# A change to a kernel

A Trainium2 kernel in raw Bass for eight cores. Each change is traced through the code before it is run; then its result is given, and at the end why.

## The inputs

The reference program's inputs, by name, type and shape, before any split over the cores:

~~~text
L0_attn_x: float32 [4, 2048, 256]
L0_attn_mask: bool [512, 512]
L0_attn_Wq: float32 [256, 256]
L0_attn_bq: float32 [256]
L0_attn_Wk: float32 [256, 256]
L0_attn_bk: float32 [256]
L0_attn_Wv: float32 [256, 256]
L0_attn_bv: float32 [256]
L0_attn_Wo: float32 [256, 256]
L0_attn_bo: float32 [256]
L0_ffn_w_gate: float32 [704, 256]
L0_ffn_w_up: float32 [704, 256]
L0_ffn_w_down: float32 [256, 704]
L0_c: float32 [4, 256]
L0_wmod: float32 [256, 1536]
~~~

## The kernel

This version passes the check below. Parts that the changes do not touch are left out, as marked.

~~~python
from contextlib import ExitStack
import concourse.bass as bass
from concourse import mybir
ALU = mybir.AluOpType
ACT = mybir.ActivationFunctionType
F32 = mybir.dt.float32
F32R = mybir.dt.float32r
AX_X = mybir.AxisListType.X
CORES = 8
P = 128
D = 256
COLUMNS = 17
DC = D // P
HEADS, DH = 16, 16
HPC = HEADS // DC
RG = 4
RW = P // RG
SETS = HEADS // RG
VE = DH + 1
FF = 704
FC = (FF + P - 1) // P
FL = FF - (FC - 1) * P
BLK = 16
SEQ = 2048
PAST = SEQ // 2 // P
OWN = SEQ // 2 // P
TILES = PAST + OWN
GT = 4
GW = GT * P
GROUPS = TILES // GT
LN_EPS = 1e-5
ATT_EPS = 1e-6
SIX = 1.0 / 6.0
TINY = 1e-12
ROUND_K = float(2 ** 22 - 4)
ROUND_C = float(2 ** 22 + 4)
TIE = 1.0 + 2.0 ** -22
HALF = FF // 2
UNITS = FC + 2 * DC
FFN_SLOT = TILES
FFN_LEAD = 4
GAIN_SLOT = 5
LAST_SLOT = FFN_SLOT + OWN + 3
SCALE_IN, DIVIDE_IN, ROUND_IN, FINISH_IN = ({k + lag: [k] for k in range(FC)} for lag in range(-1, 3))
# ... lines 45 to 47 left out
ABS_IN = dict(ROUND_IN)
WEIGHT_JOBS_IN = {4: [("gu", 0, 0, 0)], 5: [("gu", 0, 1, 0), ("gu", 0, 0, 1)], 6: [("gu", 0, 1, 1)], 7: [("gu", 1, 0, 0)],
                  8: [("gu", 1, 1, 0)], 9: [("gu", 1, 0, 1), ("gu", 1, 1, 1)], 11: [("wd", 0)], 13: [("wd", 1)], 14: [("wd", 2)]}
STATS_IN, NORM_IN = {0: 2, 1: 3}, {3: 2, 6: 3}
WARM_UP = 18
WEIGHT_JOBS = [job for s in sorted(WEIGHT_JOBS_IN) for job in WEIGHT_JOBS_IN[s]]
GU_JOBS = sum(job[0] == "gu" for job in WEIGHT_JOBS)
WD_JOBS = len(WEIGHT_JOBS) - GU_JOBS
def blocks(ap):
    return ap.rearrange("p (n b) -> p n b", b=BLK)
def per_block(ap, n):
    return ap.unsqueeze(2).broadcast_to([ap.shape[0], n, BLK])
def is_own(t):
    return PAST <= t < TILES
NO_JOBS = [[], [], [], []]
def front_jobs(s):
    g = s // GT + 1
    if g >= GROUPS:
        return None, NO_JOBS
    jobs = [[], [], ["xT0", "xT1"], []], [["q0"], [], ["q1", "k0"], ["k1"]], [["v0"], [], ["v1", "kt0"], ["kt1"]]
    return g, {1: jobs[0], 2: jobs[1] if g * GT >= PAST else NO_JOBS, 3: jobs[2] if g * GT >= PAST else NO_JOBS}.get(s % GT, NO_JOBS)
def work_banks():
    bank, turn = {}, 0
# ... lines 71 to 89 left out
def adaln_block(nc, x_first, x_own, columns, kv_bias, rows_in, wqkvT, woT_in, w_gate, w_up, w_down, wmod, out):
    x_tiles = (x_first.rearrange("(s p) d -> p s d", p=P), x_own.rearrange("(s p) d -> p s d", p=P))
    out_tiles = out.rearrange("(s p) d -> p s d", p=P)
    JOBS, BANK = work_banks()
    with ExitStack() as ctx:
        prep = ExitStack()
        def sb(name, shape, dtype=F32, stack=ctx):
            return stack.enter_context(nc.sbuf_tensor(name, shape, dtype))
        def sem(name):
            return ctx.enter_context(nc.semaphore(name))
        X = sb("X", [P, OWN, D])
# ... lines 101 to 104 left out
        ident = sb("ident", [P, P])
# ... lines 106 to 114 left out
        mod_f = sb("mod_f", [P, 4])
        causal = sb("causal", [P, P])
        minus_one = sb("minus_one", [P, 1])
        bnst, mv = sb("bnst", [P, GT, 6]), sb("mv", [P, GROUPS, GT, 2])
        var_eps, rstd, nmr = (sb(n, [P, GROUPS, GT]) for n in ("var_eps", "rstd", "nmr"))
        xn = sb("xn", [P, GT, D])
        hT = sb("hT", [P, 2, DC, GW])
        hqTH, hqTL = (sb(n, [P, 2, FC, P], F32R) for n in ("hqTH", "hqTL"))
        ex = sb("ex", [P, 2, GW])
        ek = sb("ek", [P, 2, D])
        phiT = sb("phiT", [P, 2, 4, GW])
        q_one = sb("q_one", [P, 2, DC, 2, P])
        ktok = sb("ktok", [P, 2, GT, D])
        vext = sb("vext", [P, 2, GT, HEADS, VE])
        sT = sb("sT", [P, 2, HEADS, P])
        state = sb("state", [P, 2, SETS, RG, RW])
        numT_sb = sb("numT_sb", [P, SETS, P])
        den, rden = sb("den", [P, HEADS]), sb("rden", [P, HEADS])
        merged = sb("merged", [P, 2, D])
        mergedT = sb("mergedT", [P, 2, DC, P])
        bnst1, mv1 = sb("bnst1", [P, 2, 6]), sb("mv1", [P, 2, 2])
        var_eps1 = sb("var_eps1", [P, 2])
        x_past = phiT[:].rearrange("p a c n -> p (a c n)")[:, 0:PAST * D].rearrange("p (t d) -> p t d", d=D)
        raw_gu = sb("raw_gu", [P, 2 * FC, D], stack=prep)
        raw_d = sb("raw_d", [P, DC, FF], stack=prep)
        wmod_sb = sb("wmod_sb", [P, DC, 6 * D], stack=prep)
        wo_raw = sb("wo_raw", [P, DC, D], stack=prep)
        siluT = sb("siluT", [P, DC], stack=prep)
        silu_rep = sb("silu_rep", [P, DC, P], stack=prep)
        brow = sb("brow", [2, 2 * D], stack=prep)
        ones, onesR = sb("ones", [2, P], stack=prep), sb("onesR", [2, P], F32R, prep)
# ... lines 146 to 155 left out
        NX, NH = D // BLK, FF // BLK
        FA = FC // 2
# ... lines 158 to 164 left out
        banks = ctx.enter_context(nc.psum_tensor("banks", [P, 8, 512], F32))
        score = banks[:, 0:4].rearrange("p b (h n) -> p b h n", n=P)
        numT = banks[:, 4, :].rearrange("p (j n) -> p j n", j=SETS)
        numer = banks[:, 4, :].rearrange("p (h e) -> p h e", e=RW)
        state_sum = banks[:, 5, 0:HEADS * VE].rearrange("p (c h e) -> p c h e", c=DC, e=VE)
        gu_ps = [banks[:, 3 * p:3 * p + 3].rearrange("p b n -> p (b n)") for p in range(2)]
        xT_ps = [banks[:, 3 * p, 0:D].rearrange("p (c n) -> p c n", c=DC) for p in range(2)]
        hTb_ps = [banks[:, 3 * p + 1, 0:(FC - FA) * P] for p in range(2)]
        hTa_ps, y_ps = banks[:, 6, 0:FA * P], banks[:, 7, 0:D]
        ha_ps = [gu_ps[p][:, 1024 - FA * P:1024 - FA * P + FF] for p in range(2)]
        in_x = [sem(f"in_x{g}") for g in range(GROUPS)]
        in_small, in_bias, in_rows, in_kv, in_q, in_wo, in_d = (
            sem(n) for n in ("in_small", "in_bias", "in_rows", "in_kv", "in_q", "in_wo", "in_d"))
        in_gu = [sem("in_gate"), sem("in_up")]
        in_mod = [sem(f"in_mod{j}") for j in range(2)]
        names = """consts zeroed silu_ready bqk_ready onecol_ready mod_full mod_ready kvb_ready
            kvbH_ready kvb_step kvb_parts_ready gain_full gain_step gain_ready rows_full rows_ready gabo_step gabo_ready
            wo_ready absmax_ready scale_ready nsc_ready rcp_ready v_ready a_ready s_ready q_ready wq_ready
            weights_full weightsH_ready guL_ready wdL_ready""".split()
        W = {n: sem("w_" + n) for n in names}
        names = """bn_ready stats_ready ve_ready rstd_ready nmr_ready xn_ready xT_ready hT_ready
            kvproj_ready vpast_ready kpast_ready qk_ready negative_ready exp_ready phi_ready q_one_ready
            v_full vext_ready kt_ready ktok_ready score_ready maskA_ready copyB_ready maskB_ready
            padded numT_ready numTsb_ready numer_ready den_ready rden_ready merged_ready kv_ready state_ready mT_ready mergedT_ready y_ready xg_ready
            x1_ready bn1_ready mv1_ready var1_ready rstd1_ready nmr1_ready""".split()
        S = {n: sem("att_" + n) for n in names}
        names = """xn xc h2 xmax xsc xnsc xr xv xa xs xqn xq xT xTH xTL gu sg h hmax hsc hnsc hr hv ha hs hqn hq hTa hTb
            hqTHa hqTHb hqTLa hqTLb y out pad""".split()
        F = {n: sem("f_" + n + "_ready") for n in names}
        stored = sem("stored")
        def after(engine, semaphore, count):
            if count > 0:
                engine.wait_ge(semaphore, count)
        units = [raw_gu[:, 2 * u:2 * u + 2, :].rearrange("p j d -> p (j d)") for u in range(FC)]
        units += [raw_d[:, r, HALF * n:HALF * n + HALF] for n in range(2) for r in range(DC)]
        width = [u.shape[1] for u in units]
        def weight_parts(job):
            if job[0] == "wd":
                k = 2 * job[1]
                if k + 2 < FC:
                    return "wd", [(P, 0, k), (P, D, k + 1)]
                return "wd", [(P, 0, k), (FL, D, k + 1)]
            _, m, kc, part = job
            w = 512 if part == 0 else FF - 512
            return "gu", (kc, m * FF + 512 * part, w)
        def last_of_part(n):
            return max([m + 1 for m in range(n) if WEIGHT_JOBS[m][3] == WEIGHT_JOBS[n][3]], default=0)
        def phi_of(t):
            return phiT[:, (t // GT) % 2, :, (t % GT) * P:(t % GT + 1) * P]
        def work(*job):
            return banks[:, BANK[job], :]
        def x_of(t):
            return X[:, t - PAST, :] if t >= PAST else x_past[:, t, :]
        QK = ("q0", "q1", "k0", "k1")
        def pieces(T):
            return ((0, FA * P), (FA * P, FF)) if T in (0, OWN - 1) else ((0, FF),)
        def made(T, piece=None):
            if T < 0:
                return 0
            return sum(len(pieces(t)) for t in range(T)) + (len(pieces(T)) if piece is None else piece + 1)
        block = ctx.enter_context(nc.Block())
        @block.sync
        def _(sp):
            def load_x(g):
                half, at = divmod(GT * g, PAST)
                target = (x_past, X)[half]
                sp.dma_start(target[:, at:at + GT, :], x_tiles[half][:, at:at + GT, :]).then_inc(in_x[g], 16)
            def load_gu(m, w):
                sp.dma_start(raw_gu[:, FC * m:FC * m + FC - 1, :],
                             w[0:(FC - 1) * P, :].rearrange("(j p) d -> p j d", p=P)).then_inc(in_gu[m], 16)
                sp.dma_start(raw_gu[0:FL, FC * m + FC - 1, :], w[(FC - 1) * P:FF, :]).then_inc(in_gu[m], 16)
# ... lines 236 to 248 left out
            for T in range(OWN):
                sp.wait_ge(F["out"], T + 1)
                sp.dma_start(out_tiles[:, T, :], X[:, T, :]).then_inc(stored, 16)
            sp.wait_ge(stored, 16 * OWN)
        @block.gpsimd
        def _(pool):
            def constants():
                for m in range(2):
                    nc.gpsimd.memset(raw_gu[FL:P, FC * m + FC - 1, :], 0.0).then_inc(W["zeroed"], 1)
                pool.wait_ge(W["zeroed"], 2)
                nc.gpsimd.memset(ident[:], 0.0).then_inc(W["consts"], 1)
                nc.gpsimd.memset(causal[:], 1.0).then_inc(W["consts"], 1)
                nc.gpsimd.memset(mhalf[:], -0.5).then_inc(W["consts"], 1)
                nc.gpsimd.memset(ones[:], 1.0).then_inc(W["consts"], 1)
                nc.gpsimd.memset(minus_one[:], -1.0).then_inc(W["consts"], 1)
                nc.gpsimd.memset(state[:].rearrange("p a j r e -> p (a j r e)"), 0.0).then_inc(S["padded"], 1)
                pool.wait_ge(W["consts"], 5)
                nc.gpsimd.affine_select(out=ident[:], in_=ident[:], compare_op=ALU.not_equal, fill=1.0,
                                        base=0, pattern=[[-1, P]], channel_multiplier=1).then_inc(W["consts"], 1)
                nc.gpsimd.affine_select(out=causal[:], in_=causal[:], compare_op=ALU.is_ge, fill=0.0,
                                        base=0, pattern=[[1, P]], channel_multiplier=-1).then_inc(W["consts"], 1)
            def front_rstd(g):
                pool.wait_ge(S["ve_ready"], g + 1)
                nc.gpsimd.tensor_tensor(rstd[:, g], var_eps[:, g], mhalf[:], ALU.pow).then_inc(S["rstd_ready"], 1)
            def fp4_divide(k):
                n = width[k] // BLK
                pool.wait_ge(W["rcp_ready"], k + 1)
                after(pool, W["q_ready"], k - 1)
                nc.gpsimd.tensor_tensor(blocks(qv[:, k % 2, 0:width[k]]), blocks(units[k]),
                                        per_block(rcp[:, k, 0:n], n), ALU.mult).then_inc(W["v_ready"], 1)
            def fp4_scale(k):
                n = width[k] // BLK
                pool.wait_ge(W["absmax_ready"], k + 1)
                nc.gpsimd.tensor_scalar(nsc[:, k, 0:n], amax[:, k, 0:n], -SIX, -TINY, ALU.mult, ALU.min).then_inc(W["nsc_ready"], 1)
                if k >= FC:
                    r = (k - FC) % DC
# ... lines 285 to 292 left out
            def weights_low(job):
                n = WEIGHT_JOBS.index(job)
                kc, lo, w = weight_parts(job)[1]
                pool.wait_ge(W["weightsH_ready"], n + 1)
                nc.gpsimd.tensor_tensor(guL[:, kc, lo:lo + w], gu_whole[:, lo % FF:lo % FF + w], guH[:, kc, lo:lo + w],
                                        ALU.subtract).then_inc(W["guL_ready"], 1)
            def output_weights():
                pool.wait_ge(in_wo, 16)
                pool.wait_ge(in_rows, 16)
                pool.wait_ge(W["gabo_step"], 3)
                nc.gpsimd.tensor_tensor(woT[:], wo_raw[:], ga_row[:].unsqueeze(1).broadcast_to([P, DC, D]),
                                        ALU.mult).then_inc(W["wo_ready"], 1)
                nc.gpsimd.tensor_tensor(gabo[:], bo_row, ga_row[:], ALU.mult).then_inc(W["gabo_ready"], 1)
            def attention(s):
                if is_own(s):
                    u = s - PAST
                    b = sT[:, u % 2, HPC:HEADS]
                    pool.wait_ge(S["copyB_ready"], u + 1)
                    nc.gpsimd.affine_select(out=b, in_=b, compare_op=ALU.is_ge, fill=0.0, base=0,
                                            pattern=[[0, HPC], [1, P]], channel_multiplier=-1).then_inc(S["maskB_ready"], 1)
                if is_own(s - 3) and (s - 3) % 2:
                    n, two = (s - 3 - PAST) // 2 + 1, slice(s - 4 - PAST, s - 2 - PAST)
                    pool.wait_ge(S["var1_ready"], n)
                    nc.gpsimd.tensor_tensor(rstd1[:, two], var_eps1[:], mhalf[:, 0:2], ALU.pow).then_inc(S["rstd1_ready"], 1)
            def feed_forward(T):
                def there(ahead):
                    return 0 <= T + ahead < OWN
                if there(2):
                    x, t = T % 2, (T + 2) % 4
                    nc.gpsimd.tensor_scalar(xnsc[:, t, :], xmax[:, t, :], -SIX, -TINY, ALU.mult, ALU.min).then_inc(F["xnsc"], 1)
                    pool.wait_ge(F["xqn"], T + 3)
                    after(pool, F["xT"], T + 1)
# ... lines 325 to 333 left out
                if there(-1):
                    p, t = (T - 1) % 2, (T - 1) % 4
                    if T == 1:
                        nc.gpsimd.memset(ha[:, :, FF:FC * P], 0.0).then_inc(F["pad"], 1)
                    nc.gpsimd.tensor_scalar(hnsc[:, t, :], hmax[:, t, :], -SIX, -TINY, ALU.mult, ALU.min).then_inc(F["hnsc"], 1)
                    pool.wait_ge(F["hnsc"], T)
                    for n, (lo, hi) in enumerate(pieces(T - 1)):
# ... lines 341 to 344 left out
                if there(4):
                    x = T % 2
                    pool.wait_ge(F["xn"], T + 5)
                    nc.gpsimd.tensor_tensor(xc[:, x, :], f_xn[:, x, :], cb_row[:], ALU.mult).then_inc(F["xc"], 1)
                    pool.wait_ge(F["xc"], T + 5)
                    nc.gpsimd.tensor_tensor(h2[:, T % 4, :], xc[:, x, :], sb_row[:], ALU.add).then_inc(F["h2"], 1)
                if there(0):
                    for n, (lo, hi) in enumerate(pieces(T)):
# ... lines 353 to 360 left out
            for s in range(-1, LAST_SLOT):
# ... lines 362 to 374 left out
                if is_own(s - 1):
                    pool.wait_ge(S["xn_ready"], (s - 1) // GT * GT + GT)
                    pool.wait_ge(W["gabo_ready"], 1)
                    nc.gpsimd.tensor_tensor(x_of(s - 1), x_of(s - 1), gabo[:], ALU.add).then_inc(S["xg_ready"], 1)
                if s >= FFN_SLOT - FFN_LEAD:
                    if s == FFN_SLOT - FFN_LEAD:
# ... lines 381 to 387 left out
        def _(act):
            def loads():
                act.dma_start(small[:], columns).then_inc(in_small, 16)
                act.dma_start(brow[:], kv_bias).then_inc(in_bias, 16)
            def condition():
                act.wait_ge(in_small, 16)
                nc.scalar.activation(siluT[:], cT, ACT.Silu).then_inc(W["silu_ready"], 1)
                nc.scalar.activation(silu_rep[:], cT.unsqueeze(2).broadcast_to([P, DC, P]), ACT.Silu).then_inc(W["silu_ready"], 1)
            def biases_high():
                act.wait_ge(W["kvb_ready"], 1)
                act.wait_ge(W["consts"], 5)
                nc.scalar.activation(kvbH[:], brow[:], ACT.Copy)
                nc.scalar.activation(onesR[:], ones[:], ACT.Copy).then_inc(W["kvbH_ready"], 1)
            def rows(n):
                act.wait_ge(W["rows_full"], n + 1)
                b = work("rows", n)
                if n == 0:
                    nc.scalar.activation(ga_row[:], b[:, 0:D], ACT.Copy)
                    nc.scalar.activation(sb_row[:], b[:, D:2 * D], ACT.Copy).then_inc(W["rows_ready"], 1)
                else:
                    nc.scalar.activation(cb_row[:], b[:, 0:D], ACT.Copy, bias=1.0).then_inc(W["rows_ready"], 1)
            def fp4_abs(k):
                act.wait_ge(W["v_ready"], k + 1)
                after(act, W["wq_ready"], k - 1)
                nc.scalar.activation(qa[:, k % 2, 0:width[k]], qv[:, k % 2, 0:width[k]], ACT.Abs,
                                     scale=ROUND_K).then_inc(W["a_ready"], 1)
# ... lines 414 to 427 left out
            def norm(g):
                act.wait_ge(S["nmr_ready"], g)
                act.wait_ge(in_x[g], 16)
                after(act, S["xT_ready"], 2 * g)
                for k in range(GT):
                    nc.scalar.activation(xn[:, k, :], x_of(GT * g + k), ACT.Identity, scale=rstd[:, g, k:k + 1],
                                         bias=nmr[:, g, k:k + 1]).then_inc(S["xn_ready"], 1)
            def modulate(g, ch):
                act.wait_ge(S["xT_ready"], 2 * g + ch + 1)
                if g == 0:
                    act.wait_ge(W["mod_ready"], 1)
                if g >= 2:
                    act.wait_ge(S["kvproj_ready"], GT * (g - 1))
                nc.scalar.activation(hT[:, g % 2, ch, :], work("front", g, f"xT{ch}"), ACT.Identity,
                                     scale=mod_f[:, 2 + ch:3 + ch], bias=mod_f[:, ch:ch + 1]).then_inc(S["hT_ready"], 1)
            def past_values(t):
                par, k = (t // GT) % 2, t % GT
                b = work("kv", t)
                act.wait_ge(S["kvproj_ready"], t + 1)
                after(act, S["kpast_ready"], t - 1)
                nc.scalar.activation(ek[:, t % 2, :], b[:, 0:D], ACT.Exp, bias=minus_one[:, 0:1])
                nc.scalar.activation(vext[:, par, k, :, 0:DH], b[:, D:2 * D].rearrange("p (h e) -> p h e", e=DH), ACT.Identity,
                                     scale=flag).then_inc(S["vpast_ready"], 1)
            def negative(g, j):
                n = 4 * (g - PAST // GT)
                act.wait_ge(S["qk_ready"], n + j + 1)
                if n + j == 0:
                    act.wait_ge(W["bqk_ready"], 1)
                after(act, S["phi_ready"], n - 1 + j)
                nc.scalar.activation(ex[:, j % 2, :], work("front", g, QK[j]), ACT.Relu,
                                     scale=-1.0, bias=bqkn[:, j:j + 1]).then_inc(S["negative_ready"], 1)
            def exponential(g, j):
                act.wait_ge(S["negative_ready"], 4 * (g - PAST // GT) + j + 1)
                nc.scalar.activation(ex[:, j % 2, :], ex[:, j % 2, :], ACT.Exp, scale=-1.0).then_inc(S["exp_ready"], 1)
            def queries_by_parity(t):
                u = t - PAST
                act.wait_ge(S["phi_ready"], 4 * (u // GT) + 4)
                after(act, S["score_ready"], u - 1)
                for e in range(2):
                    last = nc.scalar.activation(q_one[:, u % 2, :, e, :], phi_of(t)[:, 0:2, :], ACT.Identity, scale=parity[:, e:e + 1])
                last.then_inc(S["q_one_ready"], 1)
            def keys(g, j):
                act.wait_ge(S["kt_ready"], 2 * (g - PAST // GT) + j + 1)
                nc.scalar.activation(ktok[:, g % 2, 2 * j:2 * j + 2, :],
                                     work("front", g, f"kt{j}").rearrange("p (t d) -> p t d", t=2),
                                     ACT.Copy).then_inc(S["ktok_ready"], 1)
            def attention(s):
# ... lines 475 to 484 left out
                if is_own(s):
                    u = s - PAST
                    act.wait_ge(S["score_ready"], u + 1)
                    nc.scalar.activation(sT[:, u % 2, HPC:HEADS].rearrange("p h n -> p (h n)"),
                                         banks[:, 2:4].rearrange("p b n -> p (b n)"), ACT.Copy).then_inc(S["copyB_ready"], 1)
                if "q0" in jobs:
                    exponential(g, 0)
                if is_own(s - 2):
                    u = s - 2 - PAST
                    act.wait_ge(S["mT_ready"], u + 1)
                    nc.scalar.activation(mergedT[:, u % 2].rearrange("p c n -> p (c n)"), work("mT", s - 2)[:, 0:D],
                                         ACT.Copy).then_inc(S["mergedT_ready"], 1)
                if is_own(s - 1):
                    u = s - 1 - PAST
                    act.wait_ge(S["numT_ready"], u + 1)
                    after(act, S["numer_ready"], u)
                    nc.scalar.activation(numT_sb[:], numT, ACT.Copy).then_inc(S["numTsb_ready"], 1)
                if "xT0" in jobs:
                    modulate(g, 0)
# ... lines 504 to 512 left out
                def there(ahead):
                    return 0 <= T + ahead < OWN
# ... lines 515 to 567 left out
        def _(pe):
            emptied = [None] * 8
            def take(bank, until):
                if emptied[bank] is not None:
                    pe.wait_ge(*emptied[bank])
                emptied[bank] = until
                return banks[:, bank, :]
            def mod_columns(b, chunks):
                for n, j in enumerate(chunks):
                    for kc in range(DC):
                        last = nc.tensor.matmul(b[:, n:n + 1], wmod_sb[:, kc, j * P:(j + 1) * P], siluT[:, kc:kc + 1],
                                                start=(kc == 0), stop=(kc == DC - 1))
                return last
# ... lines 581 to 619 left out
            def past_projection(t):
# ... lines 621 to 629 left out
                if t == 0:
                    pe.wait_ge(W["kvb_parts_ready"], 1)
                nc.tensor.matmul(b, onesR[:], kvb_parts[:], start=False, stop=True).then_inc(S["kvproj_ready"], 1)
            def front(g, job):
                bank, o = BANK[("front", g, job)], g - PAST // GT
                if job in ("xT0", "xT1"):
                    ch = int(job[2])
                    b = take(bank, (S["hT_ready"], 2 * g + (ch + 1 if g else DC)))
                    if g == 0:
                        pe.wait_ge(W["consts"], 7)
                    for k in range(GT):
                        pe.wait_ge(S["xn_ready"], GT * g + k + 1)
                        last = nc.tensor.transpose(b[:, k * P:(k + 1) * P], xn[:, k, ch * P:(ch + 1) * P], ident[:])
                    last.then_inc(S["xT_ready"], 1)
                elif job in QK:
                    j = QK.index(job)
                    b = take(bank, (S["phi_ready"], 4 * o + j + 1))
                    if j == 0:
                        pe.wait_ge(S["hT_ready"], 2 * g + 2)
                        pe.wait_ge(in_q, 16)
                    for kc in range(DC):
                        last = nc.tensor.matmul(b, wqkv[:, kc, j * P:(j + 1) * P], hT[:, g % 2, kc, :],
                                                start=(kc == 0), stop=(kc == DC - 1))
                    last.then_inc(S["qk_ready"], 1)
                elif job in ("v0", "v1"):
                    j = int(job[1])
                    b = take(bank, (S["vext_ready"], 2 * o + j + 1))
                    for k in range(2):
                        tok = slice((2 * j + k) * P, (2 * j + k + 1) * P)
                        for kc in range(DC):
                            last = nc.tensor.matmul(b[:, k * D:(k + 1) * D], hT[:, g % 2, kc, tok], wqkv[:, kc, 2 * D:3 * D],
                                                    start=(kc == 0), stop=(kc == DC - 1))
                    last.then_inc(S["v_full"], 1)
                else:
                    j = int(job[2])
                    b = take(bank, (S["ktok_ready"], 2 * o + j + 1))
                    pe.wait_ge(S["phi_ready"], 4 * o + 4)
                    for k in range(2):
                        for ch in range(DC):
                            last = nc.tensor.transpose(b[:, k * D + ch * P:k * D + (ch + 1) * P],
                                                       phiT[:, g % 2, 2 + ch, (2 * j + k) * P:(2 * j + k + 1) * P], ident[:])
                    last.then_inc(S["kt_ready"], 1)
            def scores(t):
                for ch in range(DC):
                    for r in range(RG):
                        rows = slice(32 * r, 32 * r + 32)
                        last = nc.tensor.matmul(score[:, r, 2 * ch:2 * ch + 2, :].rearrange("p h n -> p (h n)"),
                                                phi_of(t)[rows, 2 + ch, :], q_one[rows, (t - PAST) % 2, ch].rearrange("p e n -> p (e n)"))
                last.then_inc(S["score_ready"], 1)
            def numerators(t):
                u, par, k = t - PAST, (t // GT) % 2, t % GT
                pe.wait_ge(S["state_ready"], u + 1)
                if k == 0:
                    pe.wait_ge(S["vext_ready"], 2 * (u // GT) + 2)
                after(pe, S["merged_ready"], u)
                for j in range(SETS):
                    nc.tensor.matmul(numT[:, j, :], state[:, u % 2, j].rearrange("p r e -> p (r e)"),
                                     phiT[:, par, j * RG // HPC, k * P:(k + 1) * P],
                                     start=(j == 0), stop=False, skip_group_check=True)
                pe.wait_ge(S["maskA_ready"], u + 1)
                for at in range(HEADS):
                    if at == HPC:
                        pe.wait_ge(S["maskB_ready"], u + 1)
                    head = HPC * (at // 2 % 2) + 2 * (at // 4) + at % 2
                    j, r = divmod(head, RG)
                    last = nc.tensor.matmul(numT[RW * r:RW * r + VE, j, :], vext[:, par, k, head, :], sT[:, u % 2, at, :],
                                            start=False, stop=(at == HEADS - 1), skip_group_check=True)
                last.then_inc(S["numT_ready"], 1)
            def numerators_by_token(t):
                u = t - PAST
                b = banks[:, 4, :]
                pe.wait_ge(S["numTsb_ready"], u + 1)
                for j in range(SETS):
                    last = nc.tensor.transpose(b[:, j * P:(j + 1) * P], numT_sb[:, j, :], ident[:])
                last.then_inc(S["numer_ready"], 1)
            def add_state(t):
                par, k = (t // GT) % 2, t % GT
                if t < PAST:
                    pe.wait_ge(S["kpast_ready"], t + 1)
                    if t == 0:
                        pe.wait_ge(W["onecol_ready"], 1)
                elif k == 0:
                    pe.wait_ge(S["vext_ready"], 2 * (t // GT - PAST // GT) + 2)
                    pe.wait_ge(S["ktok_ready"], 2 * (t // GT - PAST // GT) + 2)
                for ch in range(DC):
                    last = nc.tensor.matmul(state_sum[:, ch].rearrange("p h e -> p (h e)"), ktok[:, par, k, ch * P:(ch + 1) * P],
                                            vext[:, par, k, HPC * ch:HPC * (ch + 1), :].rearrange("p h e -> p (h e)"),
                                            start=(t == 0 and ch == 0), stop=(t == TILES - 2 and ch == DC - 1), skip_group_check=True)
                last.then_inc(S["kv_ready"], 1)
            def attention(s):
                g, jobs = front_jobs(s)
                own = is_own(s)
                if own:
                    u = s - PAST
                    for bank in (0, 1):
                        take(bank, (S["maskA_ready"], u + 1))
                    for bank in (2, 3):
                        take(bank, (S["copyB_ready"], u + 1))
                    pe.wait_ge(S["q_one_ready"], u + 1)
                    scores(s)
# ... lines 730 to 733 left out
                if is_own(s - 2):
                    u2 = s - 2 - PAST
                    b = take(BANK[("mT", s - 2)], (S["mergedT_ready"], u2 + 1))
                    pe.wait_ge(S["merged_ready"], u2 + 1)
                    for ch in range(DC):
                        last = nc.tensor.transpose(b[:, ch * P:(ch + 1) * P], merged[:, u2 % 2, ch * P:(ch + 1) * P], ident[:])
                    last.then_inc(S["mT_ready"], 1)
                if is_own(s - 1):
                    numerators(s - 1)
# ... lines 743 to 746 left out
                if is_own(s - 2):
                    b = take(BANK[("y", s - 2)], (S["x1_ready"], u2 + 1))
                    pe.wait_ge(S["mergedT_ready"], u2 + 1)
                    if u2 == 0:
                        pe.wait_ge(W["wo_ready"], 1)
                    for ch in range(DC):
                        last = nc.tensor.matmul(b[:, 0:D], mergedT[:, u2 % 2, ch, :], woT[:, ch, :],
                                                start=(ch == 0), stop=(ch == DC - 1))
                    last.then_inc(S["y_ready"], 1)
                if is_own(s - 1):
                    numerators_by_token(s - 1)
                for job in jobs[3]:
                    front(g, job)
            def feed_forward(T):
                def there(ahead):
                    return 0 <= T + ahead < OWN
# ... lines 763 to 804 left out
                if there(-1):
                    p = (T - 1) % 2
                    if T == 1:
                        pe.wait_ge(F["pad"], 1)
                    pe.wait_ge(F["hq"], made(T - 1, 0))
                    after(pe, F["hqTLb"], T - 1)
                    if T == 1:
                        take(6, None)
                    for f in range(FA):
                        last = nc.tensor.transpose(hTa_ps[:, f * P:(f + 1) * P], ha[:, p, f * P:(f + 1) * P], ident[:])
                    last.then_inc(F["hTa"], 1)
                    pe.wait_ge(F["hq"], made(T - 1))
                    for f in range(FA, FC):
                        last = nc.tensor.transpose(hTb_ps[p][:, (f - FA) * P:(f - FA + 1) * P], ha[:, p, f * P:(f + 1) * P], ident[:])
                    last.then_inc(F["hTb"], 1)
            pe.wait_ge(W["consts"], 7)
            for _ in range(WARM_UP):
                nc.tensor.matmul(banks[:, 7, 0:P], ident[:], causal[:], start=True, stop=True)
            for job in JOBS[-1]:
                if job[0] == "front":
                    front(0, job[2])
                else:
                    start_job(job)
            for s in range(0, LAST_SLOT):
                attention(s)
                for job in JOBS.get(s, []):
                    if job[0] in ("gain", "rows"):
                        start_job(job)
                    if job[0] == "weights":
                        weight_job(job)
                if s == TILES:
                    emptied[4], emptied[5] = (S["merged_ready"], OWN), (S["state_ready"], OWN)
                if s >= FFN_SLOT - FFN_LEAD:
                    feed_forward(s - FFN_SLOT)
        @block.vector
        def _(dve):
            def modulation():
                b = work("mod")
                dve.wait_ge(W["mod_full"], 1)
                nc.vector.tensor_copy(mod_f[:, 0:2], b[:, 0:2])
                nc.vector.tensor_scalar(mod_f[:, 2:4], b[:, 2:4], 1.0, None, ALU.add).then_inc(W["mod_ready"], 1)
            def biases():
                dve.wait_ge(in_bias, 16)
                nc.vector.tensor_scalar(brow[:, 0:D], brow[:, 0:D], 1.0, None, ALU.add).then_inc(W["kvb_ready"], 1)
                dve.wait_ge(in_small, 16)
                nc.vector.tensor_scalar(bqk1[:], bqk, 1.0, None, ALU.add)
                nc.vector.tensor_scalar(bqkn[:], bqk, -1.0, None, ALU.mult).then_inc(W["bqk_ready"], 1)
                nc.vector.tensor_copy(vext[:, :, :, :, DH:VE].rearrange("p a t h e -> p (a t) (h e)"),
                                      flag.unsqueeze(1).broadcast_to([P, 2 * GT, HEADS])).then_inc(W["onecol_ready"], 1)
            def biases_low():
                dve.wait_ge(W["kvbH_ready"], 1)
                dve.wait_ge(W["consts"], 7)
                nc.vector.tensor_tensor(kvb_rest[:], brow[:], kvbH[:], ALU.subtract).then_inc(W["kvb_step"], 1)
                dve.wait_ge(W["kvb_step"], 1)
                nc.vector.tensor_scalar(brow[:], kvbH[:], ident[0:2, 0:1], None, ALU.mult).then_inc(W["kvb_step"], 1)
                dve.wait_ge(W["kvb_step"], 2)
                nc.vector.scalar_tensor_tensor(out=kvb_parts[:], in0=kvb_rest[:], scalar=ident[0:2, 1:2], in1=brow[:],
                                               op0=ALU.mult, op1=ALU.add).then_inc(W["kvb_parts_ready"], 1)
            def guarded(g, w, step, done, first):
                nc.vector.tensor_scalar(gsign[:, 0:w], g, 0.0, 2.0, ALU.is_ge, ALU.mult)
                nc.vector.tensor_scalar(gabs[:, 0:w], g, -1.0, 0.25, ALU.mult, ALU.max).then_inc(step, 1)
                dve.wait_ge(step, first + 1)
                nc.vector.tensor_tensor(gabs[:, 0:w], gabs[:, 0:w], g, ALU.max).then_inc(step, 1)
                dve.wait_ge(step, first + 2)
                nc.vector.scalar_tensor_tensor(out=g, in0=gsign[:, 0:w], scalar=-1.0, in1=gabs[:, 0:w],
                                               op0=ALU.add, op1=ALU.mult).then_inc(done, 1)
            def gain_columns():
                dve.wait_ge(W["gain_full"], 1)
                nc.vector.tensor_copy(gains[:], work("gain")[:, 0:DC]).then_inc(W["gain_step"], 1)
                dve.wait_ge(W["gain_step"], 1)
                guarded(gains[:], DC, W["gain_step"], W["gain_ready"], 1)
            def gain_row():
                dve.wait_ge(W["rows_ready"], 1)
                dve.wait_ge(W["gain_ready"], 1)
                guarded(ga_row[:], D, W["gabo_step"], W["gabo_step"], 0)
            def fp4_scales(k):
# ... lines 881 to 886 left out
                nc.vector.tensor_reduce(amax[:, k, 0:n], blocks(units[k]), axis=AX_X, op=ALU.max,
                                        apply_absolute_value=True).then_inc(W["absmax_ready"], 1)
                dve.wait_ge(W["absmax_ready"], k + 1)
                nc.vector.tensor_scalar(sclr[:, k, 0:n], amax[:, k, 0:n], SIX * TIE, TINY, ALU.mult, ALU.max).then_inc(W["scale_ready"], 1)
                dve.wait_ge(W["scale_ready"], k + 1)
                nc.vector.reciprocal(rcp[:, k, 0:n], sclr[:, k, 0:n]).then_inc(W["rcp_ready"], 1)
            def fp4_round(k):
                w = width[k]
                dve.wait_ge(W["a_ready"], k + 1)
                after(dve, W["q_ready"], k)
                nc.vector.scalar_tensor_tensor(out=qs[:, 0:w], in0=qa[:, k % 2, 0:w], scalar=ROUND_C,
                                               in1=qv[:, k % 2, 0:w], op0=ALU.max, op1=ALU.add).then_inc(W["s_ready"], 1)
                dve.wait_ge(W["s_ready"], k + 1)
                nc.vector.scalar_tensor_tensor(out=qa[:, k % 2, 0:w], in0=qa[:, k % 2, 0:w], scalar=ROUND_C,
                                               in1=qs[:, 0:w], op0=ALU.max, op1=ALU.subtract).then_inc(W["q_ready"], 1)
            def weights_low(job):
                n = WEIGHT_JOBS.index(job)
                b = work("weights", *job)
                dve.wait_ge(W["weightsH_ready"], n + 1)
                for rows, col, k in weight_parts(job)[1]:
                    last = nc.vector.tensor_tensor(wdL[0:rows, k, :], b[0:rows, col:col + D], wdH[0:rows, k, :], ALU.subtract)
                last.then_inc(W["wdL_ready"], 1)
            def stats(g):
                dve.wait_ge(in_x[g], 16)
                after(dve, S["stats_ready"], g)
                for k in range(GT):
                    nc.vector.bn_stats(bnst[:, k, :], x_of(GT * g + k)).then_inc(S["bn_ready"], 1)
                dve.wait_ge(S["bn_ready"], 4 * g + 4)
                for k in range(GT):
                    last = nc.vector.bn_aggr(mv[:, g, k, :], bnst[:, k, :])
                last.then_inc(S["stats_ready"], 1)
                dve.wait_ge(S["stats_ready"], g + 1)
                nc.vector.tensor_scalar(var_eps[:, g], mv[:, g, :, 1], LN_EPS, None, ALU.add).then_inc(S["ve_ready"], 1)
            def norm_shift(g):
                dve.wait_ge(S["rstd_ready"], g + 1)
                nc.vector.scalar_tensor_tensor(out=nmr[:, g], in0=mv[:, g, :, 0], scalar=-1.0, in1=rstd[:, g],
                                               op0=ALU.mult, op1=ALU.mult).then_inc(S["nmr_ready"], 1)
            def first_norm():
                dve.wait_ge(S["rstd_ready"], 1)
                for k in range(GT):
                    nc.vector.tensor_scalar(xn[:, k, :], x_of(k), mv[:, 0, k, 0:1], rstd[:, 0, k:k + 1], ALU.subtract,
                                            ALU.mult).then_inc(S["xn_ready"], 1)
            def first_modulate():
                dve.wait_ge(S["xT_ready"], 2)
                dve.wait_ge(W["mod_ready"], 1)
                nc.vector.tensor_scalar(hT[:, 0, 1, :], work("front", 0, "xT1"), mod_f[:, 3:4], mod_f[:, 1:2], ALU.mult,
                                        ALU.add).then_inc(S["hT_ready"], 1)
            def past_keys(t):
                par, k = (t // GT) % 2, t % GT
                dve.wait_ge(S["vpast_ready"], t + 1)
                nc.vector.scalar_tensor_tensor(out=ktok[:, par, k, :], in0=work("kv", t)[:, 0:D], scalar=1.0,
                                               in1=ek[:, t % 2, :], op0=ALU.max, op1=ALU.min).then_inc(S["kpast_ready"], 1)
            def phi(g, j):
                n = 4 * (g - PAST // GT) + j + 1
                dve.wait_ge(S["exp_ready"], n)
                if n == 1:
                    dve.wait_ge(S["xn_ready"], PAST)
                nc.vector.scalar_tensor_tensor(out=phiT[:, g % 2, j, :], in0=work("front", g, QK[j]),
                                               scalar=bqk1[:, j:j + 1], in1=ex[:, j % 2, :],
                                               op0=ALU.add, op1=ALU.max).then_inc(S["phi_ready"], 1)
            def values(g, j):
                dve.wait_ge(S["v_full"], 2 * (g - PAST // GT) + j + 1)
                if j == 0:
                    dve.wait_ge(S["kv_ready"], GT * (g - 1))
                    dve.wait_ge(in_rows, 16)
                b = work("front", g, f"v{j}")
                two = vext[:, g % 2, 2 * j:2 * j + 2]
                nc.vector.memset(two[:, :, :, DH:VE], 1.0)
                for k in range(2):
                    last = nc.vector.tensor_tensor(two[:, k, :, 0:DH], b[:, k * D:(k + 1) * D].rearrange("p (h e) -> p h e", e=DH),
                                                   bv_row.rearrange("p (h e) -> p h e", e=DH), ALU.add)
                last.then_inc(S["vext_ready"], 1)
            def attention(s):
                g, jobs = front_jobs(s)
                jobs = sum(jobs, [])
                if is_own(s):
                    u = s - PAST
                    dve.wait_ge(S["score_ready"], u + 1)
                    nc.vector.tensor_tensor(sT[:, u % 2, 0:HPC], banks[:, 0:2].rearrange("p b (h n) -> p (b h) n", n=P),
                                            causal[:].unsqueeze(1).broadcast_to([P, HPC, P]), ALU.mult).then_inc(S["maskA_ready"], 1)
                if s < PAST:
                    past_keys(s)
                if "q0" in jobs:
                    phi(g, 0)
                if "v0" in jobs:
                    values(g, 0)
                if "q1" in jobs:
                    phi(g, 1)
                    phi(g, 2)
                if "v1" in jobs:
                    values(g, 1)
                if is_own(s):
                    u = s - PAST
                    dve.wait_ge(S["kv_ready"], s)
                    if u == 0:
                        dve.wait_ge(S["padded"], 1)
                    of_chunk = state[:, u % 2].rearrange("p (c j) r e -> p c (j r) e", c=DC)
                    for ch in range(DC):
                        last = nc.vector.tensor_tensor(of_chunk[:, ch, :, 0:VE], state_sum[:, ch],
                                                       headmask.unsqueeze(2).broadcast_to([P, HPC, VE]), ALU.mult)
                    last.then_inc(S["state_ready"], 1)
                if is_own(s - 2):
                    u, t = s - 2 - PAST, s - 2
                    dve.wait_ge(S["y_ready"], u + 1)
                    dve.wait_ge(S["xg_ready"], u + 1)
                    nc.vector.tensor_tensor(x_of(t), work("y", t)[:, 0:D], x_of(t), ALU.add).then_inc(S["x1_ready"], 1)
                if is_own(s - 1):
                    o = s - 1 - PAST
                    dve.wait_ge(S["numer_ready"], o + 1)
                    nc.vector.tensor_scalar(den[:], numer[:, :, DH], ATT_EPS, None, ALU.add).then_inc(S["den_ready"], 1)
                    dve.wait_ge(S["den_ready"], o + 1)
                    nc.vector.reciprocal(rden[:], den[:]).then_inc(S["rden_ready"], 1)
                    dve.wait_ge(S["rden_ready"], o + 1)
                    nc.vector.tensor_tensor(merged[:, o % 2, :].rearrange("p (h e) -> p h e", e=DH), numer[:, :, 0:DH],
                                            rden[:].unsqueeze(2).broadcast_to([P, HEADS, DH]), ALU.mult).then_inc(S["merged_ready"], 1)
                if "k1" in jobs:
                    phi(g, 3)
# ... lines 1004 to 1019 left out
            def feed_forward(T):
                def there(ahead):
                    return 0 <= T + ahead < OWN
# ... lines 1023 to 1039 left out
                if there(3):
                    dve.wait_ge(F["h2"], T + 4)
                    nc.vector.tensor_reduce(xmax[:, u, :], blocks(h2[:, u, :]), axis=AX_X, op=ALU.max,
                                            apply_absolute_value=True).then_inc(F["xmax"], 1)
                if there(2):
                    dve.wait_ge(F["xs"], T + 3)
# ... lines 1046 to 1066 left out
                if there(0):
                    t = T % 4
                    for n, (lo, hi) in enumerate(pieces(T)):
# ... lines 1070 to 1078 left out
                        nc.vector.tensor_reduce(hmax[:, t, of_blocks], blocks(h[:, T % 2, lo:hi]), axis=AX_X, op=ALU.max,
                                                apply_absolute_value=True).then_inc(F["hmax"], 1)
                        dve.wait_ge(F["hmax"], m)
                        nc.vector.tensor_scalar(hsc[:, t, of_blocks], hmax[:, t, of_blocks], SIX * TIE, TINY, ALU.mult,
# ... lines 1083 to 1089 left out
            def fp4_steps(s):
                for k in ROUND_IN.get(s, []):
                    fp4_round(k)
                for k in SCALE_IN.get(s, []):
                    fp4_scales(k)
# ... lines 1095 to 1125 left out
def kernel(**inputs):
# ... lines 1127 to 1143 left out
    for core in range(CORES):
# ... lines 1145 to 1149 left out
    arg = {n: nc.dram_tensor(n, a.shape, mybir.dt.from_np(a.dtype), kind="ExternalInput").ap() for n, a in maps[0].items()}
    out = nc.dram_tensor("out", (half, x.shape[2]), F32, kind="ExternalOutput").ap()
# ... lines 1152 to 1156 left out
~~~

## The check

Each version is built for the chip and then run in the instruction-level simulator with its race detector on. The run must end, and the outputs must be finite and agree with the reference within bounds. A version can fail by a data race, a semaphore race, a deadlock, NaN or inf, wrong values, a read of memory that it has not written, or a refusal by the build. The simulator fills memory that was never written with NaN and refuses most reads of bytes that still belong to an earlier tile.

## Change 1, to the kernel above

~~~diff
--- before.py
+++ after.py
@@ -127,7 +127,7 @@
         ktok = sb("ktok", [P, 2, GT, D])
         vext = sb("vext", [P, 2, GT, HEADS, VE])
         sT = sb("sT", [P, 2, HEADS, P])
-        state = sb("state", [P, 2, SETS, RG, RW])
+        state = sb("state", [P, 2, DC, HPC, VE])
         numT_sb = sb("numT_sb", [P, SETS, P])
         den, rden = sb("den", [P, HEADS]), sb("rden", [P, HEADS])
         merged = sb("merged", [P, 2, D])
@@ -185,7 +185,7 @@
         names = """bn_ready stats_ready ve_ready rstd_ready nmr_ready xn_ready xT_ready hT_ready
             kvproj_ready vpast_ready kpast_ready qk_ready negative_ready exp_ready phi_ready q_one_ready
             v_full vext_ready kt_ready ktok_ready score_ready maskA_ready copyB_ready maskB_ready
-            padded numT_ready numTsb_ready numer_ready den_ready rden_ready merged_ready kv_ready state_ready mT_ready mergedT_ready y_ready xg_ready
+            numT_ready numTsb_ready numer_ready den_ready rden_ready merged_ready kv_ready state_ready mT_ready mergedT_ready y_ready xg_ready
             x1_ready bn1_ready mv1_ready var1_ready rstd1_ready nmr1_ready""".split()
         S = {n: sem("att_" + n) for n in names}
         names = """xn xc h2 xmax xsc xnsc xr xv xa xs xqn xq xT xTH xTL gu sg h hmax hsc hnsc hr hv ha hs hqn hq hTa hTb
@@ -261,7 +261,6 @@
                 nc.gpsimd.memset(mhalf[:], -0.5).then_inc(W["consts"], 1)
                 nc.gpsimd.memset(ones[:], 1.0).then_inc(W["consts"], 1)
                 nc.gpsimd.memset(minus_one[:], -1.0).then_inc(W["consts"], 1)
-                nc.gpsimd.memset(state[:].rearrange("p a j r e -> p (a j r e)"), 0.0).then_inc(S["padded"], 1)
                 pool.wait_ge(W["consts"], 5)
                 nc.gpsimd.affine_select(out=ident[:], in_=ident[:], compare_op=ALU.not_equal, fill=1.0,
                                         base=0, pattern=[[-1, P]], channel_multiplier=1).then_inc(W["consts"], 1)
@@ -678,14 +677,9 @@
                 last.then_inc(S["score_ready"], 1)
             def numerators(t):
                 u, par, k = t - PAST, (t // GT) % 2, t % GT
-                pe.wait_ge(S["state_ready"], u + 1)
                 if k == 0:
                     pe.wait_ge(S["vext_ready"], 2 * (u // GT) + 2)
                 after(pe, S["merged_ready"], u)
-                for j in range(SETS):
-                    nc.tensor.matmul(numT[:, j, :], state[:, u % 2, j].rearrange("p r e -> p (r e)"),
-                                     phiT[:, par, j * RG // HPC, k * P:(k + 1) * P],
-                                     start=(j == 0), stop=False, skip_group_check=True)
                 pe.wait_ge(S["maskA_ready"], u + 1)
                 for at in range(HEADS):
                     if at == HPC:
@@ -693,14 +687,20 @@
                     head = HPC * (at // 2 % 2) + 2 * (at // 4) + at % 2
                     j, r = divmod(head, RG)
                     last = nc.tensor.matmul(numT[RW * r:RW * r + VE, j, :], vext[:, par, k, head, :], sT[:, u % 2, at, :],
-                                            start=False, stop=(at == HEADS - 1), skip_group_check=True)
+                                            start=True, stop=True)
                 last.then_inc(S["numT_ready"], 1)
             def numerators_by_token(t):
                 u = t - PAST
                 b = banks[:, 4, :]
                 pe.wait_ge(S["numTsb_ready"], u + 1)
                 for j in range(SETS):
-                    last = nc.tensor.transpose(b[:, j * P:(j + 1) * P], numT_sb[:, j, :], ident[:])
+                    nc.tensor.matmul(b[:, j * P:(j + 1) * P], numT_sb[:, j, :], ident[:], is_transpose=True,
+                                     start=(j == 0), stop=False, skip_group_check=True)
+                pe.wait_ge(S["state_ready"], u + 1)
+                for ch in range(DC):
+                    last = nc.tensor.matmul(numer[:, HPC * ch:HPC * (ch + 1), 0:VE], phi_of(t)[:, ch, :],
+                                            state[:, u % 2, ch].rearrange("p h e -> p (h e)"),
+                                            start=False, stop=(ch == DC - 1), skip_group_check=True)
                 last.then_inc(S["numer_ready"], 1)
             def add_state(t):
                 par, k = (t // GT) % 2, t % GT
@@ -711,6 +711,8 @@
                 elif k == 0:
                     pe.wait_ge(S["vext_ready"], 2 * (t // GT - PAST // GT) + 2)
                     pe.wait_ge(S["ktok_ready"], 2 * (t // GT - PAST // GT) + 2)
+                if t >= PAST:
+                    pe.wait_ge(S["state_ready"], t - PAST + 1)
                 for ch in range(DC):
                     last = nc.tensor.matmul(state_sum[:, ch].rearrange("p h e -> p (h e)"), ktok[:, par, k, ch * P:(ch + 1) * P],
                                             vext[:, par, k, HPC * ch:HPC * (ch + 1), :].rearrange("p h e -> p (h e)"),
@@ -818,8 +820,8 @@
                         last = nc.tensor.transpose(hTb_ps[p][:, (f - FA) * P:(f - FA + 1) * P], ha[:, p, f * P:(f + 1) * P], ident[:])
                     last.then_inc(F["hTb"], 1)
             pe.wait_ge(W["consts"], 7)
-            for _ in range(WARM_UP):
-                nc.tensor.matmul(banks[:, 7, 0:P], ident[:], causal[:], start=True, stop=True)
+            for n in range(WARM_UP):
+                nc.tensor.matmul(numT[:, n % SETS, :], ident[:], causal[:], start=True, stop=True)
             for job in JOBS[-1]:
                 if job[0] == "front":
                     front(0, job[2])
@@ -978,11 +980,8 @@
                 if is_own(s):
                     u = s - PAST
                     dve.wait_ge(S["kv_ready"], s)
-                    if u == 0:
-                        dve.wait_ge(S["padded"], 1)
-                    of_chunk = state[:, u % 2].rearrange("p (c j) r e -> p c (j r) e", c=DC)
                     for ch in range(DC):
-                        last = nc.vector.tensor_tensor(of_chunk[:, ch, :, 0:VE], state_sum[:, ch],
+                        last = nc.vector.tensor_tensor(state[:, u % 2, ch], state_sum[:, ch],
                                                        headmask.unsqueeze(2).broadcast_to([P, HPC, VE]), ALU.mult)
                     last.then_inc(S["state_ready"], 1)
                 if is_own(s - 2):
~~~

### Trace

1. The hunks in order.
- `state` becomes `[P, 2, DC, HPC, VE]` = [128, 2, 2, 8, 17], formerly padded to 32 columns a head.
- Semaphore `padded` goes, with its Pool memset of `state`.
- `numerators`: the `state_ready` wait and four state matmuls go. The 16 head matmuls into bank 4 become `start=True, stop=True`.
- `numerators_by_token`: the transposes become explicit transpose matmuls, start only at j=0. A `state_ready` wait and two matmuls onto `numer` follow.
- `add_state`: a new wait on `state_ready` for t >= PAST.
- The warm-up moves from bank 7 to the four quarters of `numT` (bank 4).
- DVE: the `padded` wait goes, and the product writes `state` directly.

2. Is every byte of the new `state` written before use? DVE writes `state[:, u % 2, ch]`, [128, 8, 17], for ch 0 and 1, from `state_sum[:, ch]` of the same shape times `headmask` broadcast to [P, 8, 17]. That is the whole of one parity, 2 x 136 columns. PE reads exactly 136 columns per ch, after `state_ready >= u+1`. The memset was needed only for padding columns 17..31, which no longer exist. The buffer shrinks, so space is no issue.

3. Are rows 17..31 of each quadrant of bank 4 unwritten when ACT copies all of `numT`? A head matmul writes partitions 32r..32r+16 only. Before, the state matmuls wrote all 128 rows. The warm-up now runs `numT[:, n % SETS, :]` for n = 0..17, so the quarters 0,1,2,3,0,... are each written on all 128 partitions with ident.T @ causal, zeros and ones. PE waits for `consts >= 7` first, so both operands exist. For u=0 the leftover rows are therefore written and finite. For u=1 they hold the previous tile's `numer` data, written by transposes over 4 x 128 = 512 columns on all partitions. These values are copied and transposed only into columns 17..31 of each head, and DVE reads only 0..16. They are moved, not summed, so they do not grow.

4. Does `start=True` on each head destroy another head? Head 0 is (j 0, r 0), head 4 is (j 1, r 0): same bank and quadrant. The second start clears the bits of the first, not its data (the Trainium skill, PSUM page). Each head is one complete K=128 matmul, and nothing adds later in that layout. The outputs are disjoint in j or r. All 16 pairs are covered: `at` 0,1 give heads 0,1; `at` 2,3 give 8,9; `at` 14,15 give 14,15. Data kept.

5. Does the sum onto the transposes add rather than overwrite? At j=0 the start clears bank 4's bits over the four quadrants and writes columns 0..127. At j=1..3, without start, the bits are clear, so the chip overwrites and sets them. The skill's PSUM page exempts only 1- and 2-byte transposes from setting bits; an fp32 transpose sets them, and `numT_sb` and `ident` are fp32. The two matmuls with `start=False` then add at columns 32h..32h+16. No start lies between, and all are PE writes in program order. The old start bits from step 4 are irrelevant, as j=0 clears them.

6. Are head and chunk indices right? `numT` places head at j*4+r, and after transposition its column is 128j+32r+e = 32*head+e. `numer[:, 8*ch:8*ch+8, 0:17]` addresses heads 8ch..8ch+7. The stationary `phi_of(t)[:, ch, :]` is query features by tokens, chunk ch; the product is tokens by (head, e). The headmask limits features to their head. Formerly j*4//8 gave chunks 0,0,1,1 for the same heads, so the value is unchanged.

7. Operands: stationary [128, 128], moving [128, 136], output [128, 8, 17] with step 32 inside one 2 KiB bank; the last column is 15*32+16 = 496. Element counts match at 136. The output is a strided multi-dim pattern, with partitions in dim 0 only. It is legal by the printed rules, merely slower for noncontiguous PSUM. The transpose matmul's order (out, in, ident) equals that of the old transpose.

8. What did the removed `state_ready` wait protect? First, bank 5: DVE reads `state_sum` for tile s after `kv_ready >= s`, and `add_state(s)` must not write before that read ends. `add_state` now waits `state_ready >= t - PAST + 1`: t=8 waits 1, t=11 waits 4, t=14 waits 7. `state_ready` number u+1 follows the read for t = PAST+u. Exact. The past tiles 0..7 all precede the first read, since it needs `kv_ready >= 8`.

9. Can that wait hang? The call line of `add_state` in `attention` is left out. State for tile t needs `kv_ready >= t`, the sums of tiles 0..t-1, all earlier on PE's queue. For t=8: DVE needs 8 increments from past tiles, then gives 1. The earlier DVE work in the slot (maskA, phi, values) is fed by earlier PE jobs. No cycle among the printed lines.

10. Reuse of `state`: DVE for u=2 (slot 10) overwrites parity 0, read for u=0 by `numerators_by_token(8)` in slot 9. DVE's slot 9 waits `numer_ready >= 1`, and that increment now sits on the last state matmul. Matmuls complete in order, so the read has finished. The same holds at u=7 against u=5.

11. Query phi is now read later. `phi(g, 0)` for g=4 would be past the end; for g=3 it is written in slot 10, parity 1, whose last own reader would be group 1, a past group. There are only 4 groups, so no own group's query phi is overwritten at all. RAW: `q_one_ready` follows `phi_ready >= 4*(u//GT)+4`, waited by PE before scores.

12. Bank 4 handovers: PE head writes (after `merged_ready >= u` and `maskA_ready`) -> `numT_ready` -> ACT copy -> `numTsb_ready` -> PE transposes and sums -> `numer_ready` -> DVE den and merged -> `merged_ready`. ACT's rewrite of `numT_sb` waits `numer_ready >= u`. At u=0 only the warm-up precedes among the printed lines; `work_banks` is partly left out, so another early user of bank 4 cannot be judged. At s=16 `emptied[4]` is `merged_ready, 8`, still the last reader. `emptied[5]` remains `state_ready, 8`.

13. Does bank 7 miss its warm-up? The printed readers of work banks take columns their own job wrote: mod 0..3, gain 0..1, rows, `xT`, q/k. Its warm-up covered just 128 columns. Nothing printed relies on it.

14. Weighing: the riskiest new access is the accumulation onto transposed data, closed by the start at j=0 and the fp32 transpose setting its bits. Next is ACT's read of rows no head writes, closed by the warm-up into all four quarters. Bank 5 is closed by the new wait. Residual doubt lies in how the builder treats the 3-D output and the transpose inside a group. The forecast is a pass.

Verdict before the run: it passes the check (chance of passing: 84 in 100).

### Result

The version passed the check. It also gave the right result on a Trainium2 chip.

## Why change 1 passed

A near version failed with a data race:

~~~text
PsumBankConflict: PSUM bank conflict (core 0): PE WRITE(banks) and the earlier DVE READ(banks) both use PSUM bank 5, partitions 0-31, and nothing orders them: the earlier instruction is DVE instruction #119 and engine PE is only synchronized with DVE instructions through #117.
Prior Instruction I-2235 : DVE TensorTensor out=[dt.float32@state_set+136:[[544, 128], [1, 136]]] in=[dt.float32@banks_set+2696:[[4096, 128], [1, 136]], dt.float32@small_set+3:[[17, 128], [1, 8], [0, 17]]] op=AluOpType.mult  update:S[att_state_ready]++1
[cut]
~~~

From that version to this one:

~~~diff
--- before.py
+++ after.py
@@ -712,4 +712,6 @@
                     pe.wait_ge(S["vext_ready"], 2 * (t // GT - PAST // GT) + 2)
                     pe.wait_ge(S["ktok_ready"], 2 * (t // GT - PAST // GT) + 2)
+                if t >= PAST:
+                    pe.wait_ge(S["state_ready"], t - PAST + 1)
                 for ch in range(DC):
                     last = nc.tensor.matmul(state_sum[:, ch].rearrange("p h e -> p (h e)"), ktok[:, par, k, ch * P:(ch + 1) * P],
~~~

The change's easiest point to break is bank 5. DVE reads `state_sum` there while `add_state` keeps summing into it. Before the change, `numerators` held `pe.wait_ge(S["state_ready"], u + 1)`, which kept PE behind that read. Change 1 moves this wait into `numerators_by_token`. The place of the `add_state` call is not printed; likely it runs before that moved wait.

The near version's message fits. PE writes bank 5 against DVE #119, and PE is synchronized only through #117. The operand `banks_set+2696` is 5 x 512 + 136, so #119 is the ch 1 product, and it carries the increment of `att_state_ready`. Its output `state_set+136` is parity 0; that it is the u = 0 product is likely, since no tile is named.

The added lines, `if t >= PAST:` and `pe.wait_ge(S["state_ready"], t - PAST + 1)`, make PE wait for that increment: 1 for t = 8, 7 for t = 14. The message supplies the rule applied. The Trainium skill's PSUM page agrees: two engines on one bank and quadrant at once collide, a read included, so a semaphore must order them.

The new sum in bank 4 holds because only the j = 0 transpose has start. By the same page an fp32 transpose sets the bits, so the state matmuls add.

The trace in hindsight. The forecast was right. Step 8 decided it: it asked what the removed wait had protected, named bank 5, and matched the new count to tile t (1, 4 and 7 for t = 8, 11 and 14). Step 5 closed the other main risk. Step 9 rested on a left-out call of `add_state`, and step 12 on the unseen part of `work_banks`. The pass settles for this version that no hang arises and that the builder takes the strided output and the transposes inside the open group. The correct result on a chip supports the sum onto transposed data there too.

To carry over. When a wait moves together with its reader, list every other access that the old wait also ordered, such as a later accumulation into the PSUM bank that the other engine was reading. Then match the count of any new wait to that read.
